# A change to a kernel

A Trainium2 kernel in raw Bass. Each change is traced through the code before it is run; then its result is given, and at the end why.

## The inputs

From the reference program:

~~~python
kernel_name = 'mk_hybrid_d2_jaxref_r8_174a96'
~~~

The reference program's inputs, by name, type and shape:

~~~text
L0_attn_a_x: float32 [2, 1024, 128]
L0_attn_a_Wq: float32 [1024, 128]
L0_attn_a_Wk: float32 [256, 128]
L0_attn_a_Wv: float32 [256, 128]
L0_attn_a_Wo: float32 [128, 1024]
L0_attn_a_qA: float32 [8, 128]
L0_attn_a_qB: float32 [1024, 8]
L0_attn_a_kA: float32 [8, 128]
L0_attn_a_kB: float32 [256, 8]
L0_attn_a_vA: float32 [8, 128]
L0_attn_a_vB: float32 [256, 8]
L0_attn_a_oA: float32 [8, 1024]
L0_attn_a_oB: float32 [128, 8]
L0_attn_b_Wq: float32 [128, 128]
L0_attn_b_bq: float32 [128]
L0_attn_b_Wk: float32 [128, 128]
L0_attn_b_bk: float32 [128]
L0_attn_b_Wv: float32 [128, 128]
L0_attn_b_bv: float32 [128]
L0_attn_b_Wo: float32 [128, 128]
L0_attn_b_bo: float32 [128]
L0_ffn_gate_query: float32 [16, 128]
L0_ffn_log_temp: float32 []
L0_ffn_w1: float32 [16, 128, 512]
L0_ffn_b1: float32 [16, 512]
L0_ffn_w2: float32 [16, 512, 128]
L0_ffn_b2: float32 [16, 128]
L1_attn_a_Wq: float32 [128, 128]
L1_attn_a_Wk: float32 [128, 128]
L1_attn_a_Wv: float32 [128, 128]
L1_attn_a_Wo: float32 [128, 128]
L1_attn_b_time_decay: float32 [128]
L1_attn_b_time_first: float32 [128]
L1_attn_b_time_mix_k: float32 [1, 1, 128]
L1_attn_b_time_mix_v: float32 [1, 1, 128]
L1_attn_b_time_mix_r: float32 [1, 1, 128]
L1_attn_b_W_key: float32 [128, 128]
L1_attn_b_W_value: float32 [128, 128]
L1_attn_b_W_receptance: float32 [128, 128]
L1_attn_b_W_output: float32 [128, 128]
L1_ffn_ln1_w: float32 [128]
L1_ffn_c_attn_w: float32 [128, 384]
L1_ffn_c_proj_w: float32 [128, 128]
L1_ffn_ln2_w: float32 [128]
L1_ffn_router_w: float32 [128, 8]
L1_ffn_w1: float32 [128, 2048]
L1_ffn_w2: float32 [2048, 128]
~~~

## The kernel

This version passes the check below. Parts that the changes do not touch are left out, as marked.

~~~python
from contextlib import ExitStack, contextmanager
import concourse.bass as bass
from concourse import mybir
import numpy as np
F32 = mybir.dt.float32
U32 = mybir.dt.uint32
BF16 = mybir.dt.bfloat16
F32R = mybir.dt.float32r
ALU = mybir.AluOpType
ACT = mybir.ActivationFunctionType
AX = mybir.AxisListType.X
P = 128
B, T = 2, 1024
NT = T // P
TT = B * NT
N = B * T
HALF = 512
MASKED = -1.0e30
NQ, NKV, HD, RANK = 16, 4, 64, 8
REP = NQ // NKV
LORA_SCALE = 16 / RANK
NH, HD8 = 16, 8
L0B_SCALE = 1.0 / np.sqrt(HD8 * 2.0) / 1.5
E0, DFF0, CAP, SINK = 16, 512, 32, 6
LN_SERIES = 0.01
E1, F1, TOPK = 8, 256, 2
# ... lines 27 to 33 stand in the diff
        if self.names[name] > 1:
            name = f"{name}_{self.names[name]}"
        return self.ctx.enter_context(self.nc.sbuf_tensor(name, shape, dt))
@contextmanager
def phase(S, n_sems):
    sems = S.pool[:n_sems]
    with S.nc.Block() as block:
        yield block, sems
    nums = [s.num for s in sems]
    S.nc.multi_engine_barrier(list(S.nc.engines), sems_to_clear=range(min(nums), max(nums) + 1))
class Chain:
    def __init__(self, eng, sem):
        self.eng, self.sem, self.n = eng, sem, 0
    def mark(self, ins):
        self.n += 1
        ins.then_inc(self.sem, 1)
        return self.n
    def wait(self):
        self.eng.wait_ge(self.sem, self.n)
    def link(self, ins):
        self.mark(ins)
        self.wait()
def load(S, pairs):
    with phase(S, 1) as (block, (landed,)):
        @block.sync
        def _(sp):
            for dst, src in pairs:
                sp.dma_start(dst, src).then_inc(landed, 16)
            sp.wait_ge(landed, 16 * len(pairs))
def layer_norm(S, src, wcol=None):
# ... lines 64 to 89 left out
        def _(act):
            act.wait_ge(var_ready, 1)
            act.activation(S.rstd[:], S.rstd[:], ACT.Sqrt).then_inc(std_ready, 1)
            for g in range(TT // 4):
                act.wait_ge(tp_ready, g + 1)
                act.activation(S.XTf[:, g * HALF:(g + 1) * HALF], S.PS[:, g % 2, :], ACT.Copy,
                               scale=1.0 if wcol is None else wcol).then_inc(tp_read, 1)
class Unit:
    def __init__(self, chains, dst, bias=None, add_scale=None, rows=P, func=None, scale=None):
        self.chains, self.dst, self.bias, self.add_scale, self.rows = chains, dst, bias, add_scale, rows
        self.func, self.scale = func, scale
def products(S, units):
    on_dve = [u.add_scale is not None or (n % 2 == 0 and u.func is None) for n, u in enumerate(units)]
    before = [sum(on_dve[:n + 1]) for n in range(len(units))]
    def used(u):
        return max(sl.stop for sl, _ in u.chains)
    with phase(S, 3) as (block, (bank_ready, dve_read, act_read)):
# ... lines 107 to 119 left out
        def _(dve):
            for n, u in enumerate(units):
# ... lines 122 to 124 left out
                bank = S.PS[0:u.rows, n % 4, 0:used(u)]
                if u.add_scale is not None:
                    dve.scalar_tensor_tensor(u.dst, bank, u.add_scale, u.dst, ALU.mult, ALU.add).then_inc(dve_read, 1)
                elif u.scale is not None:
                    dve.tensor_scalar(u.dst, bank, u.scale, None, ALU.mult).then_inc(dve_read, 1)
                elif u.bias is not None:
                    dve.tensor_scalar(u.dst, bank, u.bias, None, ALU.add).then_inc(dve_read, 1)
                else:
                    dve.tensor_copy(u.dst, bank).then_inc(dve_read, 1)
        @block.scalar
        def _(act):
            for n, u in enumerate(units):
# ... lines 137 to 139 left out
                bank = S.PS[0:u.rows, n % 4, 0:used(u)]
                act.activation(u.dst, bank, u.func or (ACT.Identity if u.bias is not None else ACT.Copy),
                               bias=u.bias if u.bias is not None else 0.0,
                               scale=u.scale if u.scale is not None else 1.0).then_inc(act_read, 1)
def channel_units(S, w, dst, src=None, bias=None, func=None, scale=None):
    src = S.XTf if src is None else src
    return [Unit([(slice(0, HALF), [(w, src[:, n * HALF:(n + 1) * HALF])])], dst[:, n * HALF:(n + 1) * HALF],
                 bias=bias, func=func, scale=scale) for n in range(N // HALF)]
def token_units(S, w, dst, src=None, bias_row=None, add_scale=None):
    src = S.XTf if src is None else src
    units = []
# ... lines 151 to 160 left out
def units_of(nk):
    out = []
    for side in range(2):
        js = range(4 * side, 4 * side + 4)
# ... lines 165 to 209 stand in the diff
                if h >= BUFS:
                    sp.wait_ge(cols_ready, (h - BUFS + 1) * nu)
                F.load(sp, h, loaded[h % BUFS])
            for h in range(min(BUFS, nh)):
                load_head(h)
            for h in range(nh):
                if lead:
                    load_c(h)
                    if BUFS <= h + 2 < nh:
                        load_head(h + 2)
                elif h + BUFS < nh:
# ... lines 221 to 272 stand in the diff
                        if tri == "window":
# ... lines 274 to 333 stand in the diff
                for what, h, i in events:
                    if what == "cols":
# ... lines 336 to 365 stand in the diff
                         skip_group_check=True)
    def cols_mm(self, pe, h, kt, out, q0, q1, stop):
        S = self.S
# ... lines 369 to 414 stand in the diff
                    act.activation(S.parts[:, n % 2, i, :], xb, ACT.Copy).then_inc(part_done, 1)
        @block.vector
        def _(dve):
            for n, (x, dst, b) in enumerate(chunks):
                xb = split_b(x)[:, b, :]
                for i in range(2):
                    dve.wait_ge(part_done, 3 * n + i + 1)
                    dve.tensor_tensor(xb, xb, S.parts[:, n % 2, i, :], ALU.subtract).then_inc(rest_done, 1)
        @block.sync
        def _(sp):
# ... lines 425 to 451 stand in the diff
        return pe.matmul(out, q, self.Kl[:, c0:c1], start=False, stop=stop, skip_group_check=True)
    def cols_mm(self, pe, h, kt, out, q0, q1, stop):
        q = self.S.Qw[:, h, q0:q1]
        pe.matmul(out, self.Kh[:, kt * P:(kt + 1) * P], q, start=True, stop=False, skip_group_check=True)
# ... lines 456 to 485 stand in the diff
        wo, oa, ob = S.sb("l0a_wo", [P, 2, P]), S.sb("l0a_oa", [RANK, 2 * P]), S.sb("l0a_ob", [RANK, P])
        OT = S.sb("l0a_ot", [P, 2, T])
        cosT, sinT = S.sb("l0a_cos", [P, T]), S.sb("l0a_sin", [P, T])
        t_cos, t_sin = S.sb("l0a_tc", [P, 2, HALF]), S.sb("l0a_ts", [P, 2, HALF])
        t_sum, t_hi = S.sb("l0a_sum", [P, 2, HALF]), S.sb("l0a_hi", [P, 2, HALF], F32R)
        load(S, [(la[:], D["l0a_la"]), (ob[:], D["l0a_ob"]), (cosT[:], D["rope_cos"]), (sinT[:], D["rope_sin"])])
        with S.nc.Fori(0, B) as b:
            with phase(S, 1) as (block, (set_up,)):
                @block.gpsimd
# ... lines 495 to 500 stand in the diff
                        (slice(0, 256), [(la[:, 1, :], lb[:, 512:768])], W[:, 512:768]),
                        (slice(0, 128), [(la[:, 2, :], lb[:, 768:896])], W[:, 768:896]),
                        (slice(0, 128), [(oa[:, 0:P], ob[:])], wo[:, 0, :]),
                        (slice(0, 128), [(oa[:, P:2 * P], ob[:])], wo[:, 1, :])]
# ... lines 505 to 510 left out
                units = []
# ... lines 512 to 518 left out
                units = []
# ... lines 520 to 525 left out
        S.ctx = outer
def rope_project(S, x, jobs, cosT, sinT, t_cos, t_sin, t_sum, t_hi):
    units = [(job, n) for job in jobs for n in range(T // HALF)]
    with phase(S, 6) as (block, (bank_ready, bank_read, summed, hi_done, lo_done, copied)):
# ... lines 530 to 538 left out
        def _(dve):
            def low(u):
                (w, ws, scale, targets), n = units[u]
                dve.wait_ge(hi_done, u + 1)
                for i, (ch, hi, lo) in enumerate(targets):
                    ins = dve.scalar_tensor_tensor(lo[:, n * HALF:(n + 1) * HALF], t_sum[ch, u % 2, :], scale,
# ... lines 545 to 574 left out
def moe_l0(S, D):
    with ExitStack() as ctx:
        outer, S.ctx = S.ctx, ctx
        tA, dA = S.sb("snk_t", [P, NT, B * E0]), S.sb("snk_d", [P, NT, B * E0])
        R = B * E0
# ... lines 580 to 582 left out
        nmB, sB, lB, vB, nvB = (S.sb(f"snk_b{x}", [R, 1]) for x in ("nm", "s", "l", "v", "nv"))
# ... lines 584 to 597 left out
        PS = S.PS
# ... lines 599 to 763 left out
                def _(dve):
                    dve.wait_ge(landed, 16 * 13)
                    dve.wait_ge(eo_ready, 4)
                    for b in range(B):
                        dve.tensor_tensor(EO[:, b, eq, :], PS[:, 2 + b, 0:P], b2[:], ALU.add).then_inc(eo_read, 1)
        units = []
# ... lines 770 to 777 left out
        S.ctx = outer
def attention_l0b(S, D):
    with ExitStack() as ctx:
        outer, S.ctx = S.ctx, ctx
        Q, K, V, OT = (S.sb(f"l0b_{x}", [P, N]) for x in "qkvo")
# ... lines 783 to 789 left out
            def _(pool):
                for i, t in enumerate((Q, K)):
                    pool.tensor_tensor(sq[:, i, :], t[:], t[:], ALU.mult).then_inc(squared, 1)
# ... lines 793 to 801 left out
            def _(act):
                for i in range(2):
                    act.wait_ge(summed, i + 1)
                    act.activation(sq[:, i, :], S.PS[:, 4 * i:4 * i + 4, :].rearrange("p a c -> p (a c)"),
                                   ACT.Sqrt).then_inc(rooted, 1)
# ... lines 807 to 817 left out
        S.ctx = outer
def attention_l1a(S, D):
    with ExitStack() as ctx:
        outer, S.ctx = S.ctx, ctx
        Q, K, V, OT = (S.sb(f"l1a_{x}", [P, N]) for x in "qkvo")
# ... lines 823 to 827 left out
        S.ctx = outer
def block_l1(S, D):
    with ExitStack() as ctx:
        outer, S.ctx = S.ctx, ctx
# ... lines 832 to 834 left out
            def _(dve):
                dve.tensor_copy(Y[:], S.XN[:]).then_inc(copied, 1)
        layer_norm(S, Y, wcol=S.ln1[:])
# ... lines 838 to 845 left out
        S.ctx = ctx
        layer_norm(S, Y, wcol=S.ln2[:])
# ... lines 848 to 850 left out
            def _(dve):
                dve.tensor_tensor(S.X[:], S.X[:], Y[:], ALU.add).then_inc(added, 1)
        S.ctx = outer
def moe_l1(S, D, Y):
    lo, ex = S.sb("rt_l", [P, TT, E1]), S.sb("rt_e", [P, TT, E1])
    mx, sm = S.sb("rt_m", [P, TT]), S.sb("rt_s", [P, TT])
# ... lines 857 to 860 left out
    PS = S.PS
# ... lines 862 to 864 left out
        def _(pe):
            for t in range(TT):
                m = pe.matmul(psr[:, t, :], S.XTf[:, t * P:(t + 1) * P], S.w["router"], start=True, stop=True)
            m.then_inc(routed, 1)
        @block.scalar
        def _(act):
            act.wait_ge(shifted, 1)
            act.activation(ex[:], lo[:], ACT.Exp).then_inc(exped, 1)
# ... lines 873 to 902 left out
            def _(sp):
                sp.dma_start(W1[:], D["l1f_w1"][ep]).then_inc(landed, 16)
                sp.dma_start(W2[:], D["l1f_w2"][ep].rearrange("(f p) c -> p f c", p=P)).then_inc(landed, 16)
                sp.wait_ge(landed, 32)
# ... lines 907 to 927 left out
            def _(act):
                for u in range(16):
                    f, n = divmod(u, 4)
                    act.wait_ge(h_ready, u + 1)
                    act.activation(H[:, f, n * HALF:(n + 1) * HALF], PS[:, u % 4, :], ACT.Gelu).then_inc(gelu_done, 1)
# ... lines 933 to 944 left out
def rwkv(S, D):
    with ExitStack() as ctx:
        outer, S.ctx = S.ctx, ctx
# ... lines 948 to 950 left out
        K, V, R = (S.sb(f"rw_{x}", [P, N]) for x in "kvr")
# ... lines 952 to 967 left out
            def _(act):
                act.activation(wdec[:], S.tdecay[:], ACT.Exp).then_inc(to_act, 1)
        for i, (name, dst) in enumerate((("k", K), ("v", V), ("r", R))):
            with phase(S, 1) as (block, (done,)):
                @block.vector
                def _(dve):
                    ch = Chain(dve, done)
                    ch.link(dve.tensor_scalar(mixb, Xs[:, :, 1:T1], S.tmix[:, i:i + 1], None, ALU.mult))
                    dve.scalar_tensor_tensor(mixb, Xs[:, :, 0:T], om[:, i:i + 1], mixb, ALU.mult, ALU.add)
            products(S, channel_units(S, S.w["rwkv"][name], dst, src=mix, func=ACT.Sigmoid if name == "r" else None))
        u = S.tfirst[:]
        with phase(S, 3) as (block, (dve_done, exp_in, exp_out)):
# ... lines 980 to 1012 left out
            def _(act):
                for b in range(B):
                    for i, x in enumerate((A, Bc, A2, B2)):
                        act.wait_ge(exp_in, 4 * b + i + 1)
                        xb = split_b(x)[:, b, :]
                        act.activation(xb, xb, ACT.Exp).then_inc(exp_out, 1)
        products(S, token_units(S, S.w["rwkv"]["o"], S.X, src=K, add_scale=1.0))
        S.ctx = outer
SQUARES = ["l0b_q", "l0b_k", "l0b_v", "l0b_o", "l1a_q", "l1a_k", "l1a_v", "l1a_o", "c_proj",
           "rw_k", "rw_v", "rw_r", "rw_o"]
def program(nc, D, out, layers=range(8)):
    with ExitStack() as ctx:
        S = Stage(nc, ctx)
        S.X, S.XN = S.sb("x_res", [P, TT, P]), S.sb("x_norm", [P, TT, P])
        S.XTf = S.sb("x_norm_t", [P, N])
        S.stats, S.mv, S.rstd = S.sb("ln_stats", [P, TT, 6]), S.sb("ln_mv", [P, TT, 2]), S.sb("ln_rstd", [P, TT])
        S.PS = ctx.enter_context(nc.psum_tensor("psum_banks", [P, 8, HALF], F32))
# ... lines 1030 to 1038 stand in the diff
               "c_attn": c_attn[:], "c_proj": squares["c_proj"][:], "router": router[:],
               "rwkv": {x: squares[f"rw_{x}"][:] for x in "kvro"}}
        S.bq, S.bk = S.sb("bq", [P, 1]), S.sb("bk", [P, 1])
# ... lines 1042 to 1059 stand in the diff
            stages[n](S, D)
        with phase(S, 1) as (block, (stored,)):
            @block.sync
            def _(sp):
                sp.dma_start(out.rearrange("(t p) c -> p t c", p=P), S.X[:]).then_inc(stored, 16)
                sp.wait_ge(stored, 16)
def layouts(i):
    f = np.float32
    D = {"x": i["L0_attn_a_x"].reshape(N, P)}
    tr = np.transpose
    half = np.concatenate([np.arange(0, HD, 2), np.arange(1, HD, 2)])
    swap = np.concatenate([half[HD // 2:], half[:HD // 2]])
    cols = []
    for g in range(NKV):
        q, k, v = [], [], []
        for pair in range(2):
# ... lines 1076 to 1083 left out
        return np.stack([np.concatenate([tr(q[c[0]]), tr(k[c[1]]), tr(v[c[2]])], axis=1) for c in cols])
# ... lines 1085 to 1093 left out
        D[n] = tr(i[src]) if src else i["L1_ffn_c_proj_w"]
# ... lines 1095 to 1103 left out
    D["l0f_b1"] = tr(i["L0_ffn_b1"].reshape(4, 4, 4, P), (0, 3, 1, 2))
    D["l0f_b2"] = i["L0_ffn_b2"].reshape(4, 4, P)
# ... lines 1106 to 1124 stand in the diff
    D["rope_cos"], D["rope_sin"] = np.concatenate([c] * 4), np.concatenate([-s, s] * 2)
    return {n: np.ascontiguousarray(a) for n, a in D.items()}
# ... lines 1127 to 1131 left out
    D = {n: nc.dram_tensor(f"in_{n}", a.shape, mybir.dt.from_np(a.dtype), kind="ExternalInput").ap()
         for n, a in arrays.items()}
# ... lines 1134 to 1137 left out
~~~

## The check

Each version is built for the chip and then run in the instruction-level simulator with its race detector on. The run must end, and the outputs must be finite and agree with the reference within bounds. A version can fail by a data race, a semaphore race, a deadlock, NaN or inf, wrong values, a read of memory that it has not written, or a refusal by the build. The simulator fills memory that was never written with NaN and refuses most reads of bytes that still belong to an earlier tile.

## Change 1, to the kernel above

~~~diff
--- before.py
+++ after.py
@@ -27,7 +27,7 @@
 class Stage:
     def __init__(self, nc, ctx):
         self.nc, self.ctx = nc, ctx
-        self.pool = [ctx.enter_context(nc.semaphore(f"stage_sem{n}")) for n in range(24)]
+        self.pool = [ctx.enter_context(nc.semaphore(f"stage_sem{n}")) for n in range(26)]
         self.names = {}
     def sb(self, name, shape, dt=F32):
         self.names[name] = self.names.get(name, 0) + 1
@@ -165,45 +165,79 @@
         for kt in range(nk(js[-1])):
             out.append((side, kt, P * next(n for n, j in enumerate(js) if nk(j) > kt)))
     return out
-def schedule(nh, nk, lead, group):
-    nu = len(units_of(nk))
-    L = max(nu, 10)
-    spots = [j * (L - 4) // 8 for j in range(NT)] + [L - 1]
-    at = [[] for _ in range((nh + lead) * L + 8)]
+def row_groups(nk):
+    if nk(NT - 1) == 1:
+        return [(0, 1, 2, 3), (4, 5, 6, 7)]
+    return [(j,) for pair in zip(range(NT - 1, 3, -1), range(4)) for j in pair]
+def schedule(nh, nk, lead, group, row_sums):
+    units, groups = units_of(nk), row_groups(nk)
+    L = max(len(units), 6)
+    behind = (2 * L + 2 if len(groups) < NT else L + L // 2 + 1) if lead else 0
+    at = [[] for _ in range(nh * L + behind + 8)]
+    if lead:
+        for h in range(nh):
+            for r in range(len(groups)):
+                spot = h * L + r * (L - 2) // len(groups)
+                at[spot].append(("rows", h, r))
+                if row_sums:
+                    at[spot + 1].append(("row_sum", h, r))
+            at[spot + (2 if row_sums else 0)].append(("parts", h, 0))
+            at[h * L + (L - 1 if len(groups) < NT else L + 2)].append(("turn", h, 0))
     for h in range(nh):
-        if lead:
-            for j, spot in enumerate(spots):
-                at[h * L + spot].append(("rows", h, j) if j < NT else ("turn", h, 0))
-    for h in range(nh):
-        g0 = (h + lead) * L
-        for u, (side, kt, c0) in enumerate(units_of(nk)):
+        g0 = h * L + behind
+        for u, (side, kt, c0) in enumerate(units):
             at[g0 + u].insert(0, ("cols", h, u))
-            at[g0 + u + 2].append(("values", h, u))
+            at[g0 + u + 1].append(("split", h, u))
+            at[g0 + u + 3].append(("values_hi", h, u))
+            at[g0 + u + 4].append(("values_lo", h, u))
             if (h + 1) % group == 0 and kt == nk(4 * side + 3) - 1:
-                at[g0 + u + 3].append(("sums", h, side))
-                at[g0 + u + 5].append(("spread", h, side))
-                at[g0 + u + 6].append(("divide", h, side))
+                if row_sums:
+                    at[g0 + u + 3].append(("spread", h, side))
+                at[g0 + u + 5].append(("divide", h, side))
     return at
 def attention(S, F, nh, nk, tri, use_max):
-    units = units_of(nk)
-    nu, lead, PS = len(units), (2 if use_max else 0), S.PS
-    at = schedule(nh, nk, lead, F.group)
-    BUFS = 4
-    with phase(S, 22) as (block, sems):
-        (v_ready, rows_ready, max_done, split_done, c_split, c_turned, c_copied, cols_ready, exp_done, pv_done,
-         inv_ready, o_copied, spread_done, divided) = sems[:14]
-        loaded, c_loaded = sems[14:18], sems[18:22]
-        def rows_bank(m, w):
-            return PS[:, 2 * (m % 2):2 * (m % 2) + 2, :].rearrange("p a c -> p (a c)")[:, 0:w]
+    units, groups = units_of(nk), row_groups(nk)
+    nu, nr, lead, PS = len(units), len(groups), use_max, S.PS
+    at = schedule(nh, nk, lead, F.group, F.row_sums)
+    BUFS, BUFP = 4, S.Pt.shape[1]
+    with phase(S, 26) as (block, sems):
+        (v_step, rows_ready, max_done, split_done, c_split, c_turned, c_copied, cols_ready, exp_done, hi_act, hi_dve,
+         lo_pool, lo_dve, pv_done, div_step, divided, row_summed, spread_done) = sems[:18]
+        loaded, c_loaded = sems[18:22], sems[22:26]
+        def dve_has(U, every):
+            return every and U % every == every - 1
+        def wait_part(eng, U, every, usual, dve):
+            n = (U + 1) // every if every else 0
+            if dve_has(U, every):
+                eng.wait_ge(dve, n)
+            else:
+                eng.wait_ge(usual, U + 1 - n)
+        def hi_made(eng, U):
+            wait_part(eng, U, F.hi_every, hi_act, hi_dve)
+        def lo_made(eng, U):
+            wait_part(eng, U, F.lo_every, lo_pool, lo_dve)
+        def lo_part(eng, U, c0, done):
+            hi_made(eng, U)
+            eng.wait_ge(exp_done, U + 1)
+            if U >= BUFP:
+                eng.wait_ge(pv_done, U - BUFP + 1)
+            b = U % BUFP
+            eng.tensor_tensor(S.Pl[:, b, c0:HALF], S.Pt[:, b, c0:HALF], S.Ph[:, b, c0:HALF].bitcast(F32),
+                              ALU.subtract).then_inc(done, 1)
+        banks = (4, 5) if lead else (0, 1, 2, 3, 4, 5)
+        turns = [e for events in at for e in events if e[0] in ("rows", "turn", "spread")]
+        turn_of = {e: m for m, e in enumerate(turns)}
+        def rows_bank(e, w):
+            m = turn_of[e] % 2
+            return PS[:, 2 * m:2 * m + 2, :].rearrange("p a c -> p (a c)")[:, 0:w]
         def c_psum(h):
-            return rows_bank(9 * h + 8, 64)[0:3 * NT, :].bitcast(BF16)
+            return rows_bank(("turn", h, 0), 64)[0:F.parts_rows, :].bitcast(BF16)
         @block.sync
         def _(sp):
             def load_c(h):
                 sp.wait_ge(c_copied, h + 1)
-                for i in range(3):
-                    sp.dma_start(F.c_rows(h)[i:i + 1, :],
-                                 S.ct[NT * i:NT * (i + 1), h % 2, :]).then_inc(c_loaded[h % BUFS], 16)
+                for i, rows in enumerate(F.c_rows(h)):
+                    sp.dma_start(rows, S.ct[24 * i:24 * (i + 1), h % 2, :]).then_inc(c_loaded[h % BUFS], 16)
             def load_head(h):
                 if not F.n_load:
                     return
@@ -221,52 +255,66 @@
                     load_head(h + BUFS)
         @block.gpsimd
         def _(pool):
-            for h in range(F.n_values):
-                if h >= 2:
-                    pool.wait_ge(pv_done, (h - 1) * nu)
-                F.prepare_v(pool, h).then_inc(v_ready, 1)
+            def values(h):
+                if h < F.n_values:
+                    if h >= F.v_bufs:
+                        pool.wait_ge(pv_done, (h - F.v_bufs + 1) * nu)
+                    F.prepare_v(pool, h, v_step)
+            values(0)
+            values(1)
+            for events in at:
+                for what, h, i in events:
+                    U = h * nu + i
+                    if what == "split" and not dve_has(U, F.lo_every):
+                        lo_part(pool, U, units[i][2], lo_pool)
+                    elif what == "values_lo" and i == nu - 1:
+                        values(h + 2)
         @block.tensor
         def _(pe):
             def head_loaded(h):
                 if F.n_load:
                     pe.wait_ge(loaded[h % BUFS], 16 * F.n_load * (h // BUFS + 1))
-            def rows_free(m):
-                if m >= 2:
-                    h, j = divmod(m - 2, 9)
-                    if j < NT:
-                        pe.wait_ge(max_done, h * NT + j + 1)
+            def rows_free(e):
+                if turn_of[e] >= 2:
+                    what, h, r = turns[turn_of[e] - 2]
+                    if what == "rows" and F.row_sums:
+                        pe.wait_ge(row_summed, h * nr + r + 1)
+                    elif what == "rows":
+                        pe.wait_ge(max_done, h * nr + r + 1)
+                    elif what == "spread":
+                        pe.wait_ge(divided, 2 * h + r + 1)
                     else:
                         pe.wait_ge(c_copied, h + 1)
             for events in at:
                 for what, h, i in events:
                     if what == "rows":
-                        m = 9 * h + i
                         if i == 0:
                             head_loaded(h)
-                        rows_free(m)
-                        w = nk(i) * P
-                        for c0 in range(0, w, HALF):
-                            c1 = min(c0 + HALF, w)
-                            hidden = tri is not None and c1 == w
-                            bank = rows_bank(m, c1)
-                            ins = F.rows_mm(pe, h, i, bank[:, c0:c1], c0, c1, not hidden)
-                            if hidden:
-                                ins = pe.matmul(bank[:, w - P:w], S.ident_b[:], S.tri_q[:], start=False, stop=True,
-                                                skip_group_check=True)
+                        rows_free((what, h, i))
+                        for n, j in enumerate(groups[i]):
+                            w = nk(j) * P
+                            for c0 in range(0, w, HALF):
+                                c1 = min(c0 + HALF, w)
+                                hidden = tri is not None and c1 == w
+                                bank = rows_bank((what, h, i), n * P + c1)[:, n * P:]
+                                ins = F.rows_mm(pe, h, j, bank[:, c0:c1], c0, c1, not hidden)
+                                if hidden:
+                                    ins = pe.matmul(bank[:, w - P:w], S.ident_b[:], S.tri_q[:], start=False, stop=True,
+                                                    skip_group_check=True)
                         ins.then_inc(rows_ready, 1)
                     elif what == "turn":
-                        rows_free(9 * h + 8)
+                        rows_free((what, h, i))
                         pe.wait_ge(c_split, h + 1)
-                        pe.transpose(c_psum(h), S.cs[:, h % 2, :, :].rearrange("p a j -> p (a j)"),
+                        pe.transpose(c_psum(h), S.cs[:, h % 2, 0:F.parts_rows // NT, :].rearrange("p a j -> p (a j)"),
                                      S.ident_b[:]).then_inc(c_turned, 1)
                     elif what == "cols":
                         side, kt, c0 = units[i]
                         U = h * nu + i
-                        if U >= 2:
-                            pe.wait_ge(exp_done, U - 1)
+                        if U >= len(banks):
+                            pe.wait_ge(exp_done, U - len(banks) + 1)
                         if i == 0:
                             if lead:
-                                pe.wait_ge(c_loaded[h % BUFS], 48 * (h // BUFS + 1))
+                                pe.wait_ge(c_loaded[h % BUFS], 16 * F.n_c * (h // BUFS + 1))
                             else:
                                 head_loaded(h)
                         hid = None
@@ -274,60 +322,81 @@
                             hid = (slice(0, HALF), S.tri_k[:])
                         elif tri == "diag" and 4 * side <= kt < 4 * side + 4:
                             hid = (slice(c0, c0 + P), S.tri_k[:, 0:P])
-                        bank = PS[:, 4 + U % 2, :]
+                        bank = PS[:, banks[U % len(banks)], :]
                         ins = F.cols_mm(pe, h, kt, bank[:, c0:HALF], side * HALF + c0, (side + 1) * HALF, hid is None)
                         if hid is not None:
                             ins = pe.matmul(bank[:, hid[0]], S.ident_b[:], hid[1], start=False, stop=True,
                                             skip_group_check=True)
                         ins.then_inc(cols_ready, 1)
-                    elif what == "values":
+                    elif what == "spread":
+                        rows_free((what, h, i))
+                        F.spread(pe, h, i, rows_bank((what, h, i), HALF)).then_inc(spread_done, 1)
+                    elif what == "values_hi":
                         side, kt, c0 = units[i]
                         U = h * nu + i
-                        pe.wait_ge(exp_done, U + 1)
+                        hi_made(pe, U)
                         if i == 0 and h < F.n_values:
-                            pe.wait_ge(v_ready, h + 1)
+                            pe.wait_ge(v_step, F.v_steps * (h + 1))
                         if h % F.group == 0 and kt == 0 and h >= F.group:
                             pe.wait_ge(divided, 2 * (h // F.group - 1) + side + 1)
-                        pe.matmul(PS[:, 6 + side, c0:HALF], F.v_tile(h, kt), S.Pt[:, U % 4, c0:HALF],
-                                  start=h % F.group == 0 and kt == 0,
-                                  stop=(h + 1) % F.group == 0 and kt == nk(4 * side + 3) - 1,
+                        pe.matmul(PS[0:F.m, 6 + side, c0:HALF], F.v_tile(h, kt), S.Ph[:, U % BUFP, c0:HALF],
+                                  start=h % F.group == 0 and kt == 0, stop=False, skip_group_check=True)
+                    elif what == "values_lo":
+                        side, kt, c0 = units[i]
+                        U = h * nu + i
+                        lo_made(pe, U)
+                        pe.matmul(PS[0:F.m, 6 + side, c0:HALF], F.v_tile(h, kt), S.Pl[:, U % BUFP, c0:HALF],
+                                  start=False, stop=(h + 1) % F.group == 0 and kt == nk(4 * side + 3) - 1,
                                   skip_group_check=True).then_inc(pv_done, 1)
-                    elif what == "spread" and F.spread:
-                        n = 2 * (h // F.group) + i
-                        pe.wait_ge(inv_ready, n + 1)
-                        pe.wait_ge(o_copied, n + 1)
-                        F.spread(pe, h, i).then_inc(spread_done, 1)
         @block.vector
         def _(dve):
             own = Chain(dve, split_done)
+            def three_parts(x, out, last):
+                own.link(dve.tensor_copy(out[:, 0, :], x))
+                own.link(dve.tensor_tensor(x, x, out[:, 0, :], ALU.subtract))
+                own.link(dve.tensor_copy(out[:, 1, :], x))
+                own.link(dve.tensor_tensor(x, x, out[:, 1, :], ALU.subtract))
+                ins = dve.tensor_copy(out[:, 2, :], x)
+                if last:
+                    ins.then_inc(c_split, 1)
             for events in at:
                 for what, h, i in events:
                     if what == "rows":
-                        dve.wait_ge(rows_ready, h * NT + i + 1)
-                        dve.tensor_reduce(S.nmax[:, h % 2, i:i + 1], rows_bank(9 * h + i, nk(i) * P), AX, ALU.max,
-                                          negate=True).then_inc(max_done, 1)
-                        if i == NT - 1:
-                            dve.wait_ge(max_done, (h + 1) * NT)
-                            nm, cs = S.nmax[:, h % 2, :], S.cs[:, h % 2]
-                            own.link(dve.tensor_copy(cs[:, 0, :], nm))
-                            own.link(dve.tensor_tensor(nm, nm, cs[:, 0, :], ALU.subtract))
-                            own.link(dve.tensor_copy(cs[:, 1, :], nm))
-                            own.link(dve.tensor_tensor(nm, nm, cs[:, 1, :], ALU.subtract))
-                            dve.tensor_copy(cs[:, 2, :], nm).then_inc(c_split, 1)
+                        js = groups[i]
+                        w = nk(js[0]) * P
+                        dve.wait_ge(rows_ready, h * nr + i + 1)
+                        dve.tensor_reduce(S.nmax[:, h % 2, js[0]:js[-1] + 1],
+                                          rows_bank((what, h, i), len(js) * w).rearrange("p (j k) -> p j k", k=w), AX,
+                                          ALU.max, negate=True).then_inc(max_done, 1)
+                    elif what == "parts":
+                        dve.wait_ge(max_done, (h + 1) * nr)
+                        if F.row_sums:
+                            dve.wait_ge(row_summed, (h + 1) * nr)
+                        three_parts(S.nmax[:, h % 2, :], S.cs[:, h % 2, 0:3], not F.row_sums)
+                        if F.row_sums:
+                            own.link(dve.reciprocal(S.rsum[:, h % 2, :], S.rsum[:, h % 2, :]))
+                            three_parts(S.rsum[:, h % 2, :], S.cs[:, h % 2, 3:6], True)
                     elif what == "turn":
                         dve.wait_ge(c_turned, h + 1)
                         if h >= 2:
-                            dve.wait_ge(c_loaded[(h - 2) % BUFS], 48 * ((h - 2) // BUFS + 1))
-                        dve.tensor_copy(S.ct[:, h % 2, :], c_psum(h)).then_inc(c_copied, 1)
-                    elif what == "sums":
+                            dve.wait_ge(c_loaded[(h - 2) % BUFS], 16 * F.n_c * ((h - 2) // BUFS + 1))
+                        dve.tensor_copy(S.ct[0:F.parts_rows, h % 2, :], c_psum(h)).then_inc(c_copied, 1)
+                    elif what == "split":
+                        U, c0 = h * nu + i, units[i][2]
+                        if dve_has(U, F.hi_every):
+                            dve.wait_ge(exp_done, U + 1)
+                            if U >= BUFP:
+                                dve.wait_ge(pv_done, U - BUFP + 1)
+                            dve.tensor_copy(S.Ph[:, U % BUFP, c0:HALF], S.Pt[:, U % BUFP, c0:HALF]).then_inc(hi_dve, 1)
+                        if dve_has(U, F.lo_every):
+                            lo_part(dve, U, c0, lo_dve)
+                    elif what == "divide":
                         dve.wait_ge(pv_done, h * nu + last_unit(units, i) + 1)
-                        F.sums(dve, h, i).then_inc(inv_ready, 1)
-                    elif what == "divide":
-                        n = 2 * (h // F.group) + i
-                        dve.wait_ge(inv_ready, n + 1)
-                        if F.spread:
-                            dve.wait_ge(spread_done, n + 1)
-                        F.divide(dve, h, i).then_inc(divided, 1)
+                        if F.row_sums:
+                            dve.wait_ge(spread_done, 2 * h + i + 1)
+                            F.divide(dve, h, i, div_step, divided, rows_bank(("spread", h, i), HALF))
+                        else:
+                            F.divide(dve, h, i, div_step, divided)
         @block.scalar
         def _(act):
             for events in at:
@@ -336,30 +405,36 @@
                         side, kt, c0 = units[i]
                         U = h * nu + i
                         act.wait_ge(cols_ready, U + 1)
-                        if U >= 4:
-                            act.wait_ge(pv_done, U - 3)
-                        act.activation(S.Pt[:, U % 4, c0:HALF], PS[:, 4 + U % 2, c0:HALF], ACT.Exp).then_inc(exp_done, 1)
-                    elif what == "sums" and F.spread:
-                        act.wait_ge(pv_done, h * nu + last_unit(units, i) + 1)
-                        n = 2 * (h // F.group) + i
-                        if n >= 2:
-                            act.wait_ge(divided, n - 1)
-                        F.copy_out(act, h, i).then_inc(o_copied, 1)
+                        if U >= BUFP:
+                            act.wait_ge(pv_done, U - BUFP + 1)
+                        b, bank = U % BUFP, PS[:, banks[U % len(banks)], c0:HALF]
+                        if not dve_has(U, F.hi_every):
+                            act.activation(S.Ph[:, b, c0:HALF], bank, ACT.Exp).then_inc(hi_act, 1)
+                        act.activation(S.Pt[:, b, c0:HALF], bank, ACT.Exp).then_inc(exp_done, 1)
+                    elif what == "row_sum":
+                        j = groups[i][0]
+                        act.wait_ge(max_done, h * nr + i + 1)
+                        if i == 0 and h >= 2:
+                            act.wait_ge(c_turned, h - 1)
+                        if h or i:
+                            act.wait_ge(row_summed, h * nr + i)
+                        act.activation(S.idle[:], rows_bank(("rows", h, i), T), ACT.Exp, bias=S.nmax[:, h % 2, j:j + 1],
+                                       accum_out=S.rsum[:, h % 2, j:j + 1]).then_inc(row_summed, 1)
 def last_unit(units, side):
     return max(u for u, x in enumerate(units) if x[0] == side)
 class NarrowHeads:
-    group, n_load, n_values = 8, 6, 16
-    def __init__(self, S, parts, b, V, OT):
-        self.S, self.parts, self.b, self.V, self.OT = S, parts, b, V, OT
+    group, n_load, n_values, v_bufs, v_steps, m = 4, 4, 16, 4, 1, 96
+    row_sums, parts_rows, n_c = False, 3 * NT, 1
+    def __init__(self, S, parts, b, OT, use_max):
+        self.hi_every, self.lo_every = (0, 3) if use_max else (2, 2)
+        self.S, self.parts, self.b, self.OT = S, parts, b, OT
     def load(self, sp, h, sem):
         qp, kp = self.parts
-        own = slice(HD8 * h, HD8 * (h + 1))
         for i in range(3):
-            rows = slice(24 * i, 24 * (i + 1))
-            q = qp[own, i, self.b, :].unsqueeze(0).to_broadcast([3, HD8, T])
-            k = kp[own, :, self.b, :].rearrange("r j t -> j r t")
-            sp.dma_start(self.S.Qst[rows, h % 4, :], q).then_inc(sem, 16)
-            sp.dma_start(self.S.Kst[rows, h % 4, :], k).then_inc(sem, 16)
+            sp.dma_start(self.S.Qst[24 * i:24 * (i + 1), h % 4, :],
+                         qp[h, i, :, self.b, :].unsqueeze(0).to_broadcast([3, HD8, T])).then_inc(sem, 16)
+        sp.dma_start(self.S.Kst[0:72, h % 4, :],
+                     kp[h, :, :, self.b, :].rearrange("j r t -> (j r) t").unsqueeze(0).to_broadcast([3, 24, T])).then_inc(sem, 16)
     def rows_mm(self, pe, h, j, out, c0, c1, stop):
         S = self.S
         return pe.matmul(out, S.Qst[0:96, h % 4, j * P:(j + 1) * P], S.Kst[0:96, h % 4, c0:c1], start=True, stop=stop,
@@ -369,46 +444,51 @@
         return pe.matmul(out, S.Kst[:, h % 4, kt * P:(kt + 1) * P], S.Qst[:, h % 4, q0:q1], start=True, stop=stop,
                          skip_group_check=True)
     def c_rows(self, h):
-        return self.S.Qst[96:99, h % 4, :]
-    def prepare_v(self, pool, h):
-        S = self.S
-        v0, s0 = (0, 64) if h < 8 else (64, 0)
-        mask = S.rowmask[:, h, :, :]
-        pool.tensor_tensor(S.Vm[:, h % 2, :, v0:v0 + 64], self.V[:, self.b, :, v0:v0 + 64],
-                           mask[:, :, v0:v0 + 64].to_broadcast([P, NT, 64]), ALU.mult)
-        return pool.tensor_copy(S.Vm[:, h % 2, :, s0:s0 + 64], mask[:, :, s0:s0 + 64].to_broadcast([P, NT, 64]))
+        return [self.S.Qst[96:99, h % 4, :]]
+    def prepare_v(self, pool, h, step):
+        S, c = self.S, HD8 * (h % 4)
+        to = S.Vm[:, h % 4, :, 0:64].rearrange("p t (i c) -> p t i c", i=2)[:, :, :, c:c + HD8]
+        pool.tensor_copy(to, S.Vs[:, self.b, :, :, HD8 * h:HD8 * (h + 1)]).then_inc(step, 1)
     def v_tile(self, h, kt):
-        return self.S.Vm[:, h % 2, kt, :]
-    def halves(self, h):
-        return (slice(0, 64), slice(64, 72)) if h < 8 else (slice(64, 128), slice(0, 8))
-    def sums(self, dve, h, side):
-        ch, sm = self.halves(h)
-        return dve.reciprocal(self.S.Rs[sm, side, :], self.S.PS[sm, 6 + side, :])
-    def copy_out(self, act, h, side):
-        ch, sm = self.halves(h)
-        return act.activation(self.S.Ou[ch, side, :], self.S.PS[ch, 6 + side, :], ACT.Copy)
-    def spread(self, pe, h, side):
-        ch, sm = self.halves(h)
-        return pe.matmul(self.S.PS[ch, 6 + side, :], self.S.sel[sm, ch], self.S.Rs[sm, side, :], start=True, stop=True)
-    def divide(self, dve, h, side):
-        ch, sm = self.halves(h)
-        return dve.tensor_tensor(self.OT[ch, self.b, side * HALF:(side + 1) * HALF], self.S.Ou[ch, side, :],
-                                 self.S.PS[ch, 6 + side, :], ALU.mult)
-def split_heads(S, jobs):
+        return self.S.Vm[:, h % 4, kt, :]
+    def divide(self, dve, h, side, step, divided):
+        S, g = self.S, h // 4
+        n, cols, ch = 2 * g + side, slice(side * HALF, (side + 1) * HALF), slice(32 * g, 32 * (g + 1))
+        bank = S.PS[:, 6 + side, :]
+        dve.tensor_copy(S.Ou[ch, side, :], bank[32:64, :]).then_inc(step, 1)
+        dve.tensor_copy(S.Rs[ch, side, :], bank[64:96, :]).then_inc(step, 1)
+        done = 2 * n + (n == NH // 2 - 1)
+        dve.wait_ge(step, done + 1)
+        dve.tensor_tensor(S.Ou[ch, side, :], bank[0:32, :], S.Ou[ch, side, :], ALU.add).then_inc(divided, 1)
+        if h == NH - 1:
+            dve.wait_ge(step, done + 2)
+            dve.reciprocal(S.Rs[:, side, :], S.Rs[:, side, :]).then_inc(step, 1)
+            dve.wait_ge(step, done + 3)
+            dve.wait_ge(divided, n + 1)
+            dve.tensor_tensor(self.OT[:, self.b, cols], S.Ou[:, side, :], S.Rs[:, side, :], ALU.mult)
+def split_heads(S, jobs, V):
     chunks = [(x, dst, b) for x, dst in jobs for b in range(B)]
-    with phase(S, 4) as (block, (part_done, rest_done, stored, ones_set)):
+    with phase(S, 5) as (block, (part_done, rest_done, stored, ones_set, v_hi)):
         @block.gpsimd
         def _(pool):
             for i, t in enumerate((S.Qst, S.Kst)):
                 pool.memset(t[64:128, :, :], 0.0).then_inc(ones_set, 1)
             pool.wait_ge(ones_set, 2)
             pool.memset(S.Kst[96:99, :, :], 1.0).then_inc(ones_set, 1)
+            pool.wait_ge(ones_set, 3)
+            for b in range(B):
+                hi, lo = S.Vs[:, b, :, 0, :], S.Vs[:, b, :, 1, :]
+                pool.tensor_copy(hi, V[:, b]).then_inc(v_hi, 1)
+                pool.wait_ge(v_hi, b + 1)
+                pool.tensor_tensor(lo, V[:, b], hi.bitcast(F32), ALU.subtract)
+            for h in range(4):
+                pool.tensor_copy(S.Vm[:, h, :, :], S.rowmask[:, h:h + 1, :].to_broadcast([P, NT, 96])).then_inc(ones_set, 1)
         @block.scalar
         def _(act):
             for n, (x, dst, b) in enumerate(chunks):
                 xb = split_b(x)[:, b, :]
                 if n >= 2:
-                    act.wait_ge(stored, 16 * (n - 1))
+                    act.wait_ge(stored, 48 * (n - 1))
                 for i in range(3):
                     if i:
                         act.wait_ge(rest_done, 2 * n + i)
@@ -425,27 +505,33 @@
             for n, (x, dst, b) in enumerate(chunks):
                 sp.wait_ge(part_done, 3 * n + 3)
                 if n >= 1:
-                    sp.wait_ge(stored, 16 * n)
-                sp.dma_start(dst[:, :, b, :], S.parts[:, n % 2, :, :]).then_inc(stored, 16)
-            sp.wait_ge(stored, 16 * len(chunks))
+                    sp.wait_ge(stored, 48 * n)
+                for i in range(3):
+                    sp.dma_start(dst[:, i, :, b, :], S.parts[:, n % 2, i, :]).then_inc(stored, 16)
+            sp.wait_ge(stored, 48 * len(chunks))
 def narrow_attention(S, Q, K, V, OT, nk, tri, use_max):
     with ExitStack() as ctx:
         outer, S.ctx = S.ctx, ctx
         S.Qst, S.Kst = S.sb("q_stack", [P, 4, T], BF16), S.sb("k_stack", [P, 4, T], BF16)
         S.parts = S.sb("parts", [P, 2, 3, T], BF16)
-        S.Vm = S.sb("v_masked", [P, 2, NT, P])
+        S.Vm = S.sb("v_masked", [P, 4, NT, 96], F32R)
         S.Rs, S.Ou = S.sb("sum_inv", [P, 2, HALF]), S.sb("o_sum", [P, 2, HALF])
-        split_heads(S, [(Q, S.q_parts), (K, S.k_parts)])
+        S.Pt, S.Ph, S.Pl = (S.sb(n, [P, 8, HALF], dt) for n, dt in (("probs", F32), ("probs_hi", F32R), ("probs_lo", F32R)))
+        S.Vs = S.sb("v_split", [P, B, NT, 2, P], F32R)
+        V = V.rearrange("p (b t c) -> p b t c", b=B, c=P)
+        split_heads(S, [(Q, S.q_parts), (K, S.k_parts)], V)
         with S.nc.Fori(0, B) as b:
-            F = NarrowHeads(S, (S.q_parts, S.k_parts), b, V.rearrange("p (b t c) -> p b t c", b=B, c=P), split_b(OT))
+            F = NarrowHeads(S, (S.q_parts, S.k_parts), b, split_b(OT), use_max)
             attention(S, F, NH, nk, tri, use_max)
         S.ctx = outer
 def split_b(t):
     return t.rearrange("p (b t) -> p b t", b=B)
 class WideHeads:
-    group, n_load, n_values, spread = 1, 0, 2, None
-    def __init__(self, S, Kh, Kl, Vs, OT):
-        self.S, self.Kh, self.Kl, self.Vs, self.OT = S, Kh, Kl, Vs, OT
+    group, n_load, n_values, v_bufs, v_steps, m = 1, 0, 1, 1, 2, P
+    row_sums, parts_rows, n_c = True, 6 * NT, 2
+    hi_every, lo_every = 3, 3
+    def __init__(self, S, Kh, Kl, V, OT):
+        self.S, self.Kh, self.Kl, self.V, self.OT = S, Kh, Kl, V, OT
     def rows_mm(self, pe, h, j, out, c0, c1, stop):
         q = self.S.Qw[:, h, j * P:(j + 1) * P]
         pe.matmul(out, q, self.Kh[:, c0:c1], start=True, stop=False, skip_group_check=True)
@@ -456,30 +542,34 @@
         pe.matmul(out, self.Kl[:, kt * P:(kt + 1) * P], q, start=False, stop=False, skip_group_check=True)
         return pe.matmul(out, self.S.ones_b[:], self.S.crow[:, h, q0:q1], start=False, stop=stop, skip_group_check=True)
     def c_rows(self, h):
-        return self.S.crow[0:3, h, :]
-    def prepare_v(self, pool, h):
-        o = h % 2
-        pool.memset(self.S.Vm[:, o, :, HD * (1 - o):HD * (2 - o)], 1.0)
-        return pool.tensor_copy(self.S.Vm[:, o, :, HD * o:HD * (o + 1)], self.Vs[:, :, HD * o:HD * (o + 1)])
+        return [self.S.crow[0:3, h, :], self.S.irow[0:3, h, :]]
+    def prepare_v(self, pool, h, step):
+        hi, lo = self.S.Vm[:, :, 0:HD], self.S.Vm[:, :, HD:P]
+        pool.tensor_copy(hi, self.V[:, :, 0:HD]).then_inc(step, 1)
+        pool.wait_ge(step, 1)
+        pool.tensor_tensor(lo, self.V[:, :, 0:HD], hi.bitcast(F32), ALU.subtract).then_inc(step, 1)
     def v_tile(self, h, kt):
-        return self.S.Vm[:, h % 2, kt, :]
-    def halves(self, h):
-        a, b = slice(0, HD), slice(HD, P)
-        return (a, b) if h % 2 == 0 else (b, a)
-    def sums(self, dve, h, side):
-        ch, sm = self.halves(h)
-        return dve.reciprocal(self.S.Rs[ch, side, :], self.S.PS[sm, 6 + side, :])
-    def divide(self, dve, h, side):
-        ch, sm = self.halves(h)
-        return dve.tensor_tensor(self.OT[ch, h // 2, side * HALF:(side + 1) * HALF], self.S.PS[ch, 6 + side, :],
-                                 self.S.Rs[ch, side, :], ALU.mult)
+        return self.S.Vm[:, kt, :]
+    def spread(self, pe, h, side, out):
+        return pe.matmul(out, self.S.ones_b[:], self.S.irow[:, h, side * HALF:(side + 1) * HALF], start=True, stop=True)
+    def divide(self, dve, h, side, step, divided, inv):
+        S, n, ch = self.S, 2 * h + side, slice(HD * (h % 2), HD * (h % 2 + 1))
+        bank, o = S.PS[:, 6 + side, :], S.Ou[ch, side, :]
+        dve.tensor_copy(o, bank[HD:P, :]).then_inc(step, 1)
+        dve.wait_ge(step, 2 * n + 1)
+        dve.tensor_tensor(o, bank[0:HD, :], o, ALU.add).then_inc(step, 1)
+        dve.wait_ge(step, 2 * n + 2)
+        dve.tensor_tensor(self.OT[ch, h // 2, side * HALF:(side + 1) * HALF], o, inv[ch, :], ALU.mult).then_inc(divided, 1)
 def attention_l0a(S, D):
     with ExitStack() as ctx:
         outer, S.ctx = S.ctx, ctx
         V = S.sb("l0a_v", [P, NT, P])
         Kh, Kl = S.sb("l0a_kh", [P, T], F32R), S.sb("l0a_kl", [P, T], F32R)
         S.Qw, S.crow = S.sb("l0a_qw", [P, REP, T], F32R), S.sb("l0a_crow", [P, REP, T], BF16)
-        S.Vm, S.Rs = S.sb("l0a_vm", [P, 2, NT, P]), S.sb("l0a_rs", [P, 2, HALF])
+        S.irow = S.sb("l0a_irow", [P, REP, T], BF16)
+        S.Vm, S.Ou = S.sb("l0a_vm", [P, NT, P], F32R), S.sb("l0a_ou", [P, 2, HALF])
+        S.Pt, S.Ph, S.Pl = (S.sb("l0a_" + n, [P, 6, HALF], dt) for n, dt in (("p", F32), ("ph", F32R), ("pl", F32R)))
+        S.idle = S.sb("l0a_idle", [P, T], BF16)
         Xb = S.sb("l0a_xb", [P, T])
         W = S.sb("l0a_w", [P, 896])
         lb, la = S.sb("l0a_lb", [RANK, 896]), S.sb("l0a_la", [RANK, 3, P])
@@ -495,6 +585,7 @@
                 def _(pool):
                     pool.tensor_copy(Xb[:], split_b(S.XTf)[:, b, :])
                     pool.memset(S.crow[:], 0.0)
+                    pool.memset(S.irow[:], 0.0)
             with S.nc.Fori(0, NKV) as g:
                 load(S, [(W[:], D["l0a_w"][g]), (lb[:], D["l0a_lb"][g]), (wo[:], D["l0a_wo"][g]), (oa[:], D["l0a_oa"][g])])
                 lora = [(slice(0, HALF), [(la[:, 0, :], lb[:, 0:512])], W[:, 0:512]),
@@ -1030,9 +1121,10 @@
         S.ident, S.group = (S.sb(x, [P, P]) for x in ("ident", "group_ones"))
         S.ones = S.sb("ones", [P, P])
         S.iota, S.tokid = S.sb("iota", [P, T]), S.sb("token_id", [P, NT])
-        S.rowmask, S.sel = S.sb("rowmask", [P, NH, 1, P]), S.sb("sel", [P, P])
+        S.rowmask = S.sb("rowmask", [P, 4, 96])
         S.ident_b, S.ones_b, S.tri_q = (S.sb(x, [P, P], BF16) for x in ("ident_b", "ones_b", "tri_q"))
         S.tri_k = S.sb("tri_k", [P, HALF], BF16)
+        hidden_q, hidden_k = S.sb("hidden_q", [P, P]), S.sb("hidden_k", [P, P])
         squares = {n: S.sb(f"w_{n}", [P, P]) for n in SQUARES}
         c_attn, router, S.gq = S.sb("w_c_attn", [P, 3 * P]), S.sb("w_router", [P, E1]), S.sb("w_gq", [P, E0])
         S.w = {"L0_attn_b": {x: squares[f"l0b_{x}"][:] for x in "qkvo"}, "L1_attn_a": {x: squares[f"l1a_{x}"][:] for x in "qkvo"},
@@ -1042,18 +1134,24 @@
         S.bv, S.bo = S.sb("bv", [1, P]), S.sb("bo", [1, P])
         S.ltemp, S.ln1, S.ln2 = S.sb("ltemp", [P, 1]), S.sb("ln1", [P, 1]), S.sb("ln2", [P, 1])
         S.tmix, S.tdecay, S.tfirst = S.sb("tmix", [P, 3]), S.sb("tdecay", [P, 1]), S.sb("tfirst", [P, 1])
-        S.nmax, S.cs, S.ct = S.sb("neg_max", [P, 2, NT]), S.sb("c_split", [P, 2, 3, NT], BF16), S.sb("c_turned", [3 * NT, 2, P], BF16)
-        S.Pt = S.sb("probs", [P, 4, HALF])
-        S.q_parts, S.k_parts = (nc.dram_tensor(n, (P, 3, B, T), BF16).ap() for n in ("q_parts", "k_parts"))
+        S.nmax, S.cs, S.ct = S.sb("neg_max", [P, 2, NT]), S.sb("c_split", [P, 2, 6, NT], BF16), S.sb("c_turned", [6 * NT, 2, P], BF16)
+        S.rsum = S.sb("row_sums", [P, 2, NT])
+        S.q_parts, S.k_parts = (nc.dram_tensor(n, (NH, 3, HD8, B, T), BF16).ap() for n in ("q_parts", "k_parts"))
         small = [(squares[n][:], D[n]) for n in SQUARES]
-        small += [(S.X[:], D["x"].rearrange("(t p) c -> p t c", p=P)), (S.ident[:], D["ident"]), (S.sel[:], D["sel"]), (S.ident_b[:], D["ident_b"]), (S.ones_b[:], D["ones_b"]),
-                  (S.tri_q[:], D["tri_q"]), (S.tri_k[:], D["tri_k"]),
+        small += [(S.X[:], D["x"].rearrange("(t p) c -> p t c", p=P)), (S.ident[:], D["ident"]), (hidden_q[:], D["hidden"]), (hidden_k[:], D["hidden_t"]),
                   (S.group[:], D["group"]), (S.ones[:], D["ones"]), (S.iota[:], D["iota"]), (S.tokid[:], D["tokid"]),
-                  (S.rowmask[:, :, 0, :], D["rowmask"].to_broadcast([P, NH, P])),
+                  (S.rowmask[:], D["rowmask"].to_broadcast([P, 4, 96])),
                   (c_attn[:], D["c_attn"]), (router[:], D["router"]), (S.gq[:], D["gq"]), (S.bq[:], D["bq"]), (S.bk[:], D["bk"]),
                   (S.bv[:], D["bv"]), (S.bo[:], D["bo"]), (S.ltemp[:], D["ltemp"].to_broadcast([P, 1])), (S.ln1[:], D["ln1"]),
                   (S.ln2[:], D["ln2"]), (S.tmix[:], D["tmix"]), (S.tdecay[:], D["tdecay"]), (S.tfirst[:], D["tfirst"])]
         load(S, small)
+        with phase(S, 1) as (block, (narrowed,)):
+            @block.vector
+            def _(dve):
+                dve.memset(S.ones_b[:], 1.0)
+                dve.tensor_copy(S.ident_b[:], S.ident[:])
+                dve.tensor_copy(S.tri_q[:], hidden_q[:])
+                dve.tensor_copy(S.tri_k.rearrange("p (r q) -> p r q", q=P), hidden_k[:].unsqueeze(1).to_broadcast([P, 4, P]))
         stages = [attention_l0a, moe_l0, attention_l0b, moe_l0, attention_l1a, block_l1, rwkv, block_l1]
         for n in layers:
             layer_norm(S, S.X)
@@ -1106,19 +1204,12 @@
     D["l1f_w1"] = tr(i["L1_ffn_w1"].reshape(P, 4, 2 * F1), (1, 0, 2))
     D["l1f_w2"] = i["L1_ffn_w2"].reshape(4, 2 * F1, P)
     D["ident"], D["ones"] = np.eye(P, dtype=f), np.ones((P, P), f)
-    import ml_dtypes
-    bf = ml_dtypes.bfloat16
     hidden = np.where(np.arange(P)[None, :] > np.arange(P)[:, None], f(MASKED), f(0))
-    D["tri_q"], D["tri_k"] = hidden.astype(bf), np.tile(tr(hidden), (1, 4)).astype(bf)
-    D["ident_b"], D["ones_b"] = np.eye(P).astype(bf), np.ones((P, P)).astype(bf)
+    D["hidden"], D["hidden_t"] = hidden, np.ascontiguousarray(tr(hidden))
     D["group"] = np.kron(np.eye(NH, dtype=f), np.ones((HD8, HD8), f))
     D["iota"] = np.tile(np.arange(T, dtype=f), (P, 1))
     D["tokid"] = (np.arange(P)[:, None] + P * np.arange(NT)[None, :]).astype(f)
-    own = (np.arange(P)[None, :] // HD8 == np.arange(NH)[:, None])
-    place = (64 + np.arange(NH)) % 64 % 8 + np.where(np.arange(NH) < 8, 64, 0)
-    at_sum = np.arange(P)[None, :] == place[:, None]
-    D["rowmask"] = (own | at_sum).astype(f)[None]
-    D["sel"] = (tr(at_sum).astype(f) @ own.astype(f)).astype(f)
+    D["rowmask"] = np.concatenate([np.zeros((4, 64), f), np.kron(np.eye(4, dtype=f), np.ones((1, HD8), f))], 1)[None]
     inv = (f(1) / np.power(f(10000.0), np.arange(0, HD, 2, dtype=f) / f(HD))).astype(f)
     ang = np.arange(T, dtype=f)[:, None] * inv[None, :]
     c, s = tr(np.cos(ang)), tr(np.sin(ang))
~~~

### Trace

1. Hunks in order.
- Semaphore pool goes from 24 to 26.
- `schedule` gets row groups, `row_sum`, `parts`, `split`, `values_hi`, `values_lo`, and `spread` moves to `g0 + u + 3`. `behind` replaces the two-head lead.
- `attention` takes 18 + 4 + 4 semaphores. Banks 0-3 form two turn slots. Column scores use banks 4,5 with lead, or 0-5 without. Values stay in banks 6,7.
- SP stores the parts by one DMA per `c_rows`. Pool computes low parts. PE multiplies `Ph` and `Pl`. DVE divides. ACT writes `Ph` and `Pt`, and sums rows.
- `NarrowHeads` has groups of four, 96 output rows and new DRAM layouts. `split_heads` also splits V.
- `WideHeads` gets one V buffer with halves hi|lo, plus `irow`, `idle`, `rsum`.
- Constants are made on chip, and `sel` goes.

2. Semaphores: `sems[:18]` receives 18 names, `[18:22]` and `[22:26]` four each, so 26 fit the pool.

3. Narrow layout. K rows are `(j r)` repeated three times, and Q rows 24i..24i+23 hold part i three times. Row 24i+8j+r therefore pairs Q part i with K part j, giving all nine products. There are three Q loads and one K load, so `n_load` = 4. In `kp[h, :, :, b, :]` j strides 8 times r, so the merge is legal. Rows 72:96 stay zero from the memset of 64:128, and rows 96:99 get ones for K and c for Q. Slot reuse: `load_head(h)` waits for `cols_ready` of head h-4, and `load_c(h)` follows it on SP.

4. Stores in `split_heads`. Each chunk issues three DMAs, 48 counts. Chunk n waits 48n before issuing. ACT reuses a half at n>=2 after 48(n-1), which covers chunk n-2.

5. Narrow V. Does a `Vm` slot hold stale columns? Slot h%4 starts as rowmask (zeros in 0:64, ones in 64+8(h%4)...). `prepare_v` writes only c = 8(h%4) in the hi and lo blocks, the same columns each time. Every byte is defined. For h=4 Pool waits `pv_done` >= nu; PE waits `v_step` >= h+1.

6. Narrow divide counts. n=0: done=0, copies give 1 and 2, and the add waits 1. n=6 (h=15, side 0): done=12, copies 13 and 14, reciprocal waits 14 and gives 15, and the multiply waits 15. n=7: done=14+1=15, copies 16,17, reciprocal 18. They agree. The bank's last reader carries `divided`, and VectorE's queue is strict FIFO, so PE's next start follows all reads. `Ou` and `Rs` are filled for all four 32-partition groups before the full-height reciprocal.

7. Probability buffers. With `hi_every`=2, U=5 is DVE's third: n=3, and the wait is `hi_dve` >= 3. U=4: n=2, wait `hi_act` >= 3. With 0 the DVE branch is never taken. `lo_part` waits for the hi part and `exp_done`. ACT's overwrite waits `pv_done` >= U-BUFP+1, and that matmul waited for `lo_made`, so `Pt`, `Ph`, `Pl` have been read. ACT reads the bank twice and signals PE only on the second read.

8. Row maxima and sums. `parts` waits for all `max_done` and, in wide, all `row_summed` before altering `nmax`. ACT rewrites `rsum` of h-2 after `c_turned` >= h-1, which follows `c_split`. The first `three_parts` ends on an unmarked copy, but `c_split` sits on a later DVE instruction in the same FIFO. DVE rewrites `cs` of head h after its own wait for `c_turned` of h-2.

9. Parts transfer. The transpose gives 48 rows by 128 bf16, and 64 fp32 words hold it. `ct` 0:24 flattens to `crow[0:3]` and 24:48 to `irow[0:3]`. `n_c`=2 gives waits of 32. `irow` is zeroed before, so `ones_b` times it sums three parts of 1/sum on every row.

10. Turn slots for wide with full attention: nu=16, L=16, behind=25. Row spots are 0,1,3,5,7,8,10,12, turn at L+2=18. Could `spread`'s slot be demanded before `values_lo`? Head 0, side 0: spread at 35, values_lo at 36, divide at 37. Later turns are rows(2,3) at 37 (needs rows(2,2), summed at 36) and rows(2,4) at 39, which needs the divide at 37. Side 1: spread 43, rows 44, the next at 48, divide 45. No cycle.

11. The same with a causal `nk` (L=12, behind=19): spread(0,0) at 25, then turn(1) and rows(2,2) both at 26, ahead of values_lo(0,3) at 26. rows(2,2) would wait for `divided`, which needs that values_lo: a deadlock. The row sum also reads `rows_bank(..., T)`, all 1024 columns, where j=0 would have written 128. So everything rests on whether `attention_l0a` passes a full `nk`. That call is left out. The literal T fits full attention; the large/small pairing in `row_groups` would fit a causal one.

12. Narrow window case: L=6, behind=14. Rows at 0 and 2, parts 2, turn 5, columns at 14,15. SP's `load_head(h+2)` needs columns of h-2, at 6h+3, before rows of h+2 at 6h+12. It closes. Four row tiles share one bank, and each tile's mask matmul comes directly after its own start, so a later clear of bits harms nothing.

13. PSUM between engines: ACT's row sum follows DVE's reduce of that slot by `max_done`, and PE returns only after `row_summed`. In wide divide, the final multiply reads one PSUM operand and one SBUF operand, and the add likewise. Narrow's add has one of each too. `divided` on the multiply frees both the value bank and the spread slot.

14. Wide V: Pool writes hi, waits 1, writes lo, giving `v_step` = 2, which PE awaits at h=0. Outputs 0:64 and 64:128 are hi and lo; DVE adds them into partitions 64(h%2).

15. Space. Narrow adds 48 KiB of probabilities, 16 of `Vs`, 12 of `Vm`; with stacks, parts, Q/K/V/O and residents the sum is near 189 KiB per partition, below about 208. A live `sq` would bring it near 205; its scope is left out. Wide comes to about 137 plus 45.

16. Constants: `ones_b`, `ident_b`, `tri_q`, `tri_k` are written in their own phase after `load`, before any layer.

17. Weighing: no printed line gives a fault with full attention in layer 0a. The riskiest access is the row sum over T and the spread slot, closed by `divided` in `rows_free` with the divide at 37 ahead of rows at 39. The remaining doubt is the unseen `nk`, where a causal one would deadlock. The forecast is a pass.

Verdict before the run: it passes the check (chance of passing: 69 in 100).

### Result

The version passed the check.

## Why change 1 passed

A near version failed with a data race:

~~~text
RaceCondition: Single-core race (core 0)
WRITE(neg_max) without proper synchronization with prior op READ(neg_max) which is Activation instruction #29, but this WRITE is only synchronized with Activation instructions through #28.
Prior Instruction I-1919 : ACT Activation wait:S[stage_sem16]>=6 out=[dt.bfloat16@l0a_idle_set:[[1024, 128], [1, 1024]], dt.float32@row_sums_set+4:[[16, 128], [1, 1]]] in=[dt.float32@psum_banks_set:[[4096, 128], [1, 1024]], dt.float32@neg_max_set+4:[[16, 128], [1, 1]], 1, 0] func=ActivationFunctionType.Exp  update:S[stage_sem16]++1
[cut]
~~~

From that version to this one:

~~~diff
--- before.py
+++ after.py
@@ -371,7 +371,8 @@
                     elif what == "parts":
                         dve.wait_ge(max_done, (h + 1) * nr)
+                        if F.row_sums:
+                            dve.wait_ge(row_summed, (h + 1) * nr)
                         three_parts(S.nmax[:, h % 2, :], S.cs[:, h % 2, 0:3], not F.row_sums)
                         if F.row_sums:
-                            dve.wait_ge(row_summed, (h + 1) * nr)
                             own.link(dve.reciprocal(S.rsum[:, h % 2, :], S.rsum[:, h % 2, :]))
                             three_parts(S.rsum[:, h % 2, :], S.cs[:, h % 2, 3:6], True)
~~~

In `parts`, `three_parts` subtracts in place: `dve.tensor_tensor(x, x, out[:, 0, :], ALU.subtract)` overwrites `S.nmax[:, h % 2, :]`. In wide heads ACT still reads that buffer as `bias=S.nmax[:, h % 2, j:j + 1]` in each row sum. `max_done` orders DVE only after its own reduces, not after ACT's reads. Only `dve.wait_ge(row_summed, (h + 1) * nr)` ahead of the first `three_parts` orders the overwrite. With eight one-tile groups, that is 8 for head 0.

The near version placed this wait after that call, where it guarded only the work on `S.rsum`. The message names the reader, I-1919. `stage_sem16` is `row_summed`, and its wait `>=6` gives h=0, i=6. `groups[6]` is `(4,)`, which matches `neg_max+4`. The WRITE is likely the first in-place subtract; the message gives no id for it. DVE was ordered through ACT #28 only, one short of the reader.

The rule comes from the code and the message: a writer on another engine must be ordered after the last reader, here by a wait for that reader's own increment. The Trainium skill also says the engines synchronize only through semaphores. The kernel before the change had no ACT reader of `S.nmax`, so its in-place split needed only `max_done`.

On a chip. No chip run of this version is shown, and a pass in the simulator leaves that open.

The trace in hindsight. The forecast was right. Step 8 decided it: it states that `parts` waits for all `row_summed` "before altering nmax", the very order the near version lacked. Step 17 ranked the spread slot as riskier, but that choice does not undo the closure.

One sentence of step 7 is false as worded: "ACT reads the bank twice and signals PE only on the second read". Where DVE makes the high part, ACT reads the bank once. Elsewhere the first read already increments `hi_act`, on which PE waits through `hi_made`. The reuse of the score bank rests on `exp_done`, which the last read carries, so the conclusion holds. The recounts agree: step 10's 35, 36, 37 and 39 with `behind` 25, step 11's 25 and 26 with `behind` 19, step 6's 12 to 18.

Step 11's deadlock is conditional on a causal `nk` in a left-out call; the pass shows that this case does not arise. Step 15's totals rested partly on left-out allocations; the build settles that they fit.

To carry over. When a change adds a reader on another engine to a buffer that is later modified in place, check that the wait on that reader's increment stands before the first in-place write, not merely before the use of the reader's result.
